# A change to a kernel

A Trainium2 kernel in raw Bass. Each change is traced through the code before it is run; then its result is given, and at the end why.

## The inputs

From the reference program:

~~~python
kernel_name = 'mk_xattn_ffn_d4_seqx_r8_2e6fd9'
~~~

The reference program's inputs, by name, type and shape:

~~~text
x: float32 [16, 128, 128]
ctx_1024: float32 [16, 128, 128]
mask_BxS2_bk0: bool [16, 128]
L0_xattn_wq: float32 [128, 128]
L0_xattn_bq: float32 [128]
L0_xattn_wk: float32 [128, 128]
L0_xattn_bk: float32 [128]
L0_xattn_wv: float32 [128, 128]
L0_xattn_bv: float32 [128]
L0_xattn_wo: float32 [128, 128]
L0_xattn_bo: float32 [128]
L0_ffn_w_r1: float32 [128, 32]
L0_ffn_b_r1: float32 [32]
L0_ffn_w_r2: float32 [32, 8]
L0_ffn_b_r2: float32 [8]
L0_ffn_w_h1: float32 [128, 32]
L0_ffn_b_h1: float32 [32]
L0_ffn_w_h2: float32 [32, 1]
L0_ffn_b_h2: float32 [1]
L0_ffn_expert_w1: float32 [8, 256, 64]
L0_ffn_expert_b1: float32 [8, 64]
L0_ffn_expert_w2: float32 [8, 64, 384]
L0_ffn_expert_b2: float32 [8, 384]
L0_ffn_w_s1: float32 [256, 64]
L0_ffn_b_s1: float32 [64]
L0_ffn_w_s2: float32 [64, 384]
L0_ffn_b_s2: float32 [384]
L0_ffn_shared_weight: float32 []
L0_ffn_w_f1: float32 [128, 256]
L0_ffn_b_f1: float32 [256]
L0_ffn_w_f2: float32 [256, 128]
L0_ffn_b_f2: float32 [128]
L0_ffn_integration_weight: float32 [128]
L0_ffn_mu: float32 [128]
L1_xattn_Wq: float32 [128, 128]
L1_xattn_bq: float32 [128]
L1_xattn_Wk: float32 [128, 128]
L1_xattn_bk: float32 [128]
L1_xattn_Wv: float32 [128, 128]
L1_xattn_bv: float32 [128]
L1_xattn_Wo: float32 [128, 128]
L1_xattn_bo: float32 [128]
L1_xattn_w1: float32 [64, 3]
L1_xattn_b1: float32 [64]
L1_xattn_w2: float32 [64, 64]
L1_xattn_b2: float32 [64]
L1_xattn_w3: float32 [1, 64]
L1_xattn_b3: float32 [1]
L1_ffn_router_w: float32 [128, 14]
L1_ffn_w1: float32 [14, 128, 256]
L1_ffn_b1: float32 [14, 256]
L1_ffn_w2: float32 [14, 256, 128]
L1_ffn_b2: float32 [14, 128]
L2_xattn_Wq1: float32 [128, 128]
L2_xattn_Wk1: float32 [128, 128]
L2_xattn_Wv1: float32 [128, 128]
L2_xattn_Wq2: float32 [128, 128]
L2_xattn_Wk2: float32 [128, 128]
L2_xattn_Wv2: float32 [128, 128]
L2_xattn_fc1_w: float32 [128, 128]
L2_xattn_fc1_b: float32 [128]
L2_xattn_fc2_w: float32 [128, 128]
L2_xattn_fc2_b: float32 [128]
L2_xattn_ln1_g: float32 [128]
L2_xattn_ln1_b: float32 [128]
L2_xattn_ln2_g: float32 [128]
L2_xattn_ln2_b: float32 [128]
L2_xattn_ln3_g: float32 [128]
L2_xattn_ln3_b: float32 [128]
L2_ffn_w_q: float32 [2048, 128]
L2_ffn_keys: float32 [8, 32, 2, 128]
L2_ffn_expert_down: float32 [1024, 128]
L2_ffn_expert_up: float32 [1024, 128]
L2_ffn_norm_w: float32 [128]
L3_xattn_Wq: float32 [128, 128]
L3_xattn_Wk: float32 [128, 128]
L3_xattn_Wv: float32 [128, 128]
L3_xattn_Wo: float32 [128, 128]
L3_xattn_bo: float32 [128]
L3_ffn_weight: float32 [128, 128]
L3_ffn_gate_w: float32 [8, 128]
L3_ffn_lora_U: float32 [8, 16, 128]
L3_ffn_lora_V: float32 [8, 128, 16]
~~~

## The kernel

This version passes the check below. Parts that the changes do not touch are left out, as marked.

~~~python
import concourse.bass as bass
from concourse import mybir
from contextlib import ExitStack, contextmanager
import math
F32 = mybir.dt.float32
BF16 = mybir.dt.bfloat16
U8 = mybir.dt.uint8
U32 = mybir.dt.uint32
ALU = mybir.AluOpType
ACT = mybir.ActivationFunctionType
AX = mybir.AxisListType
B, S, D = 16, 128, 128
NH, HD = 16, 8
P = 128
# ... lines 15 to 20 left out
SCORE_SCALE = float(HD) ** -0.5
MASKED = 100000.0
NEG = -1.0e30
# ... lines 24 to 26 left out
NCH = B * S // CH
@contextmanager
def cleared_semaphores(nc):
    taken = []
    def new_semaphore(name):
        taken.append(nc.alloc_semaphore(name=name))
# ... lines 33 to 36 left out
class Banks:
# ... lines 38 to 45 left out
    def bank(self, name):
        return self.banks[self.place[name][0]]
# ... lines 48 to 50 left out
    def wait_free(self, pe, name, i):
        k, value = self._value(name, i)
        pe.wait_ge(self.freed[k], value)
    def fill(self, ins, name):
        ins.then_inc(self.filled[self.place[name][0]], 1)
# ... lines 56 to 58 left out
    def free(self, ins, name):
        ins.then_inc(self.freed[self.place[name][0]], 1)
# ... lines 61 to 65 left out
        self.eng, self.sem, self.per_pass = eng, sem, per_pass
# ... lines 67 to 75 left out
class RowStats:
# ... lines 77 to 89 left out
    def scale(self, pool, first, last, rms=False, step=1):
# ... lines 91 to 125 left out
        self.row_stats.scale(pool, RowStats.KNOWN, B, rms=self.rms_gain is not None).then_inc(self.rstd_made, 1)
# ... lines 127 to 141 left out
            self.nc.tensor.transpose(self.banks[i][:, b % 4, :], self.xn[:, b, :], self.m["identity"][:, :]) \
# ... lines 143 to 161 left out
def first_layernorm(nc, m, tag, meanwhile):
    x, xnT, identity = m["x"], m["xnT"], m["identity"]
    with cleared_semaphores(nc) as new_semaphore, ExitStack() as ctx:
        def sem(name):
            return new_semaphore(f"{tag}_{name}")
# ... lines 167 to 199 left out
def cross_attention(nc, m, w, tag, meanwhile, masked_keys=False, causal=False, first=None, keys=None):
    if first is not None:
        first_layernorm(nc, m, tag + "_ln", first)
    x, xnT, ctxT, identity = m["x"], m["xnT"], m["ctxT"], m["identity"]
    kinds = range(2 * T) if keys is None else range(T, 2 * T)
    KINDS, AHEAD = len(kinds), 5 if keys is None else T
    with cleared_semaphores(nc) as new_semaphore, ExitStack() as ctx:
        def sb(name, shape):
            return ctx.enter_context(nc.sbuf_tensor(f"{tag}_{name}", shape, F32))
        def ps(name, shape):
            return ctx.enter_context(nc.psum_tensor(f"{tag}_{name}", shape, F32))
        def sem(name):
            return new_semaphore(f"{tag}_{name}")
# ... lines 213 to 255 left out
        ring = Banks(uses, [ps(f"ring{k}", [P, 4, S]) for k in range(3)], [sem(f"ring_filled{k}") for k in range(3)],
                     [sem(f"ring_freed{k}") for k in range(3)])
# ... lines 258 to 299 left out
        def _(pe):
            mm = nc.tensor.matmul
            def project(n):
# ... lines 303 to 309 left out
            def scores(b, c, half):
# ... lines 311 to 327 left out
                def rows(pair, g):
# ... lines 329 to 345 left out
            def flip(b):
# ... lines 347 to 362 left out
            def turn(c):
# ... lines 364 to 404 left out
        def _(act):
# ... lines 406 to 416 left out
            def exponentials(c, half):
# ... lines 418 to 421 left out
                nc.scalar.activation(probs[c % 2][:, 2 * pair:2 * pair + 2], scores2[:, :, :, :, :], ACT.Exp,
                                     scale=SCORE_SCALE).then_inc(exp_done, 1)
# ... lines 424 to 429 left out
            if masked_keys:
                for j in range(J):
                    nc.scalar.activation(key_mask[:, j, :, :], m["mask_bytes"][:, :, :].bitcast(U8), ACT.Identity,
                                         scale=w["mask_mult"][:, j:j + 1], bias=w["mask_add"][:, j:j + 1]) \
# ... lines 434 to 500 left out
def tempered_attention(nc, m, w, tag, meanwhile):
    x, xnT, ctxT, identity = m["x"], m["xnT"], m["ctxT"], m["identity"]
    KINDS, AHEAD = 4, 5
    PARTS = ((0, 12), (12, B))
    with cleared_semaphores(nc) as new_semaphore, ExitStack() as ctx:
        def sb(name, shape):
            return ctx.enter_context(nc.sbuf_tensor(f"{tag}_{name}", shape, F32))
        def ps(name, shape):
            return ctx.enter_context(nc.psum_tensor(f"{tag}_{name}", shape, F32))
        def sem(name):
            return new_semaphore(f"{tag}_{name}")
# ... lines 512 to 521 left out
        room = squares[1].rearrange("p g j t s -> p (g j t) s")
# ... lines 523 to 531 left out
        scores = [scores1, scores2]
# ... lines 533 to 599 left out
        def _(pe):
            mm = nc.tensor.matmul
            def project(n):
# ... lines 603 to 612 left out
            def measure(b, c, half):
# ... lines 614 to 625 left out
                def rows(pair, g):
# ... lines 627 to 643 left out
            def flip(b):
# ... lines 645 to 661 left out
            def turn_sums(c):
                pe.wait_ge(sums_stored, c + 1)
                nc.tensor.transpose(sums_ps[c % 2][:, 1, :], sums[:, :], identity[:, :]).then_inc(sums_turned, 1)
# ... lines 665 to 733 left out
            def turn(c):
# ... lines 735 to 798 left out
        def _(act):
            A = nc.scalar.activation
            def store(n):
# ... lines 802 to 806 left out
                else:
                    for j in range(J):
                        ins = A(k_heads[:, fours, t, j, :], source, ACT.Identity,
                                scale=m["parity"][:, j:j + 1], bias=w["bkj"][:, T * j + t:T * j + t + 1])
# ... lines 811 to 823 left out
            def store_means(part):
                act.wait_ge(sums_made, part + 1)
                for k, (mean, bias) in enumerate(((q_mean, w["bq"]), (k_mean, w["bk"]))):
                    for t in range(T):
                        n = B * (T * k + t)
                        ins = A(mean[:, t, batches(part)], net_ps[:, n:n + PARTS[part][1] - PARTS[part][0]], ACT.Identity,
                                scale=1.0 / S, bias=bias[:, t:t + 1])
# ... lines 831 to 845 left out
            def tempered_exponentials(c, pair):
# ... lines 847 to 849 left out
                A(probs[c % 2][:, 2 * pair:2 * pair + 2], scores[pair][:, :, :, :, :], ACT.Exp).then_inc(tempered_exped, 1)
# ... lines 851 to 890 left out
        def _(dve):
# ... lines 892 to 900 left out
            def shift(b):
                dve.wait_ge(max_flipped, b + 1)
                V.tensor_tensor(q_all[:, b, :, :], q_all[:, b, :, :],
                                side_ps[:, 0, :].unsqueeze(1).broadcast_to([P, T, S]), ALU.add).then_inc(q_shifted, 1)
# ... lines 905 to 908 left out
            def sum_rows(n):
                fours = slice(4 * (n // 2), 4 * (n // 2) + 4)
                if n % 2:
                    norm.wait_stored(dve, n // 2)
                    V.tensor_reduce(x_sums[:, fours], xnT[:, fours, :], AX.X, ALU.add).then_inc(rows_summed, 1)
                else:
                    V.tensor_reduce(ctx_sums[:, fours], ctxT[:, fours, :], AX.X, ALU.add).then_inc(rows_summed, 1)
# ... lines 916 to 946 left out
            def temper_queries(i):
                rows = q_all[:, 4 * i:4 * i + 4, :, :].rearrange("p b t s -> p (b t) s")
                factor = temper[:, 4 * i:4 * i + 4, :].rearrange("p b t -> p (b t)")
                V.tensor_tensor(rows, rows, factor.unsqueeze(2).broadcast_to([P, 4 * T, S]), ALU.mult).then_inc(q_tempered, 1)
# ... lines 951 to 1019 left out
def refine_experts(nc, m, w, tag, meanwhile):
    E, PAIRS, ITERS, DT = 8, 4, 2, 0.1
# ... lines 1022 to 1052 left out
    x, xnT, identity = m["x"], m["xnT"], m["identity"]
# ... lines 1054 to 1059 left out
    with cleared_semaphores(nc) as new_semaphore, ExitStack() as ctx:
        def sb(name, shape, dt=F32):
            return ctx.enter_context(nc.sbuf_tensor(f"{tag}_{name}", shape, dt))
        def sem(name):
            return new_semaphore(f"{tag}_{name}")
        def ps(name):
            return ctx.enter_context(nc.psum_tensor(f"{tag}_{name}", [P, CH], F32))
        def pair(name, shape, dt=F32):
# ... lines 1068 to 1141 left out
            def mm(out, lhs, rhs, start=True, stop=True):
                return nc.tensor.matmul(out, lhs, rhs, start=start, stop=stop)
# ... lines 1144 to 1247 left out
        def _(act):
# ... lines 1249 to 1292 left out
            A(sw_tanh[:, :], w["shared_weight"][:, :], ACT.Tanh, scale=0.5).then_inc(sw_made, 1)
            for i in range(NCH):
                norm.act(act, i)
            for n, it, c, g, r, part in steps():
# ... lines 1297 to 1314 left out
                if (r, part) == (1, BETA):
# ... lines 1316 to 1318 left out
                    for r_ in BRANCHES:
                        out = gated[BETA][r_][:, :]
                        A(out, out, ACT.Ln, bias=half[:, 0:1], scale=0.5).then_inc(logs_made, 1)
            stages(len(CONTROLS), 0)
        @block.vector
        def _(dve):
# ... lines 1325 to 1384 left out
            def answer(it, c):
                name, turn = f"refined_{it}{c}", turn_of("answer", it, c)
# ... lines 1387 to 1393 left out
                dve.wait_ge(x_set, turn + 1)
# ... lines 1395 to 1497 left out
def top1_experts(nc, m, w, tag, meanwhile, keys_ahead, values_ahead, last_keys, ahead_of):
    E, F2, GT = 14, 2, 4
    NT = B * S // P + E - 1
    NG = -(-NT // GT)
    LAG, RING, EARLY = 2, 5, 7
    W1, W2, B1, B2 = 0, F2 * P, 2 * F2 * P, 2 * F2 * P + F2
    x, xnT, identity = m["x"], m["xnT"], m["identity"]
    with cleared_semaphores(nc) as new_semaphore, ExitStack() as ctx:
        def sb(name, shape, dt=F32):
            return ctx.enter_context(nc.sbuf_tensor(f"{tag}_{name}", shape, dt))
        def sem(name):
# ... lines 1509 to 1515 stand in the diff
        in_row, steps, tiles, ends = sb("in_row", [P, E]), sb("over", [P, E, B]), sb("tiles", [P, E]), sb("ends", [P, E])
        offset, spread, place = sb("offset", [P, E]), sb("spread", [P, E, B]), sb("place", [P, B])
# ... lines 1518 to 1525 stand in the diff
        sorted_dram, y_dram = m["sorted_dram"], m["y_dram"]
        logits_ps, counts_ps = ps("logits_ps", [P, B, E]), ps("counts_ps", [P, 2, E])
        turn_ps = [ps(f"turn_ps{k}", [P, GT, P]) for k in range(2)]
        hidden_ps = [ps(f"hidden_ps{k}", [P, 4, P]) for k in range(2)]
        y_ps = [ps(f"y_ps{k}", [P, D]) for k in range(2)]
        logits_made, below_made, exps_made, in_row_made, counted = [
            sem(n) for n in ("logits_made", "below_made", "exps_made", "in_row_made", "counted")]
# ... lines 1533 to 1539 stand in the diff
        row_stats = RowStats(nc, m, new_semaphore, tag)
        norm = RowNorm(nc, m, new_semaphore, tag, rows, [turn_ps[0][:, :, :], turn_ps[1][:, :, :]] +
                       [hidden_ps[0][:, :, :], hidden_ps[1][:, :, :]], sb("away", [P, B]))
        ahead_made, ahead_stored, scattered_early = sem("ahead_made"), sem("ahead_stored"), sem("scattered_early")
        second, last = ahead_of
        ahead = [("keys", i, 0) for i in range(NCH)] + [("values", i, 0) for i in range(NCH)]
        ahead += [("last", i, t) for i in range(NCH) for t in range(T)]
        ahead_banks = [hidden_ps[0], hidden_ps[1], turn_ps[1]]
        block = ctx.enter_context(nc.Block())
        def group(g):
            return slice(GT * g, min(GT * g + GT, NT))
        @block.sync
        def _(sp):
            meanwhile(sp)
            sp.wait_ge(scattered_early, 16 * EARLY)
            sp.wait_ge(scattered, 16 * (B - EARLY))
# ... lines 1556 to 1587 stand in the diff
            mm = nc.tensor.matmul
            for i in range(NCH + 1):
                if i < NCH:
# ... lines 1591 to 1597 left out
            mm(counts_ps[:, 1, :], m["ones_sq"][:, :], in_row[:, :], start=True, stop=True)
            mm(counts_ps[:, 0, :], w["before"][:, :], in_row[:, :], start=True, stop=True).then_inc(counted, 1)
            for n, (kind, i, t) in enumerate(ahead):
                if n >= 3:
                    pe.wait_ge(ahead_stored, n - 2)
                if n == 2 * NCH:
                    pe.wait_ge(scattered_early, 16 * EARLY)
                bank, batches = ahead_banks[n % 3], slice(4 * i, 4 * i + 4)
                if kind == "keys":
                    ins = mm(bank[:, :, :], second["Wk2"][:, :], m["ctxT"][:, batches, :], start=True, stop=True)
                elif kind == "values":
# ... lines 1609 to 1613 left out
            def turn(g):
                pe.wait_ge(loaded[g], 16)
                if g == 1:
                    pe.wait_ge(ahead_stored, len(ahead))
# ... lines 1618 to 1624 stand in the diff
                pe.wait_ge(xs_stored, j // GT + 1)
                if j >= 2:
# ... lines 1627 to 1629 left out
                for f in range(F2):
                    ins = mm(hidden_ps[j % 2][:, f, :], held[j % RING][:, W1 + P * f:W1 + P * f + P],
                             xs[j // GT % 2][:, j % GT, :], start=True, stop=True)
                ins.then_inc(hidden_made, 1)
            def second_half(j):
                pe.wait_ge(gelu_made, F2 * (j + 1))
                if j >= 2:
                    pe.wait_ge(y_stored, j - 1)
# ... lines 1638 to 1651 left out
        def _(act):
# ... lines 1653 to 1657 left out
            for n, (kind, i, t) in enumerate(ahead):
                act.wait_ge(ahead_made, n + 1)
                bank, batches = ahead_banks[n % 3], slice(4 * i, 4 * i + 4)
                if kind == "last":
                    for j in range(J):
                        ins = A.activation(last_keys[:, batches, t, j, :], bank[:, :, :], ACT.Identity,
                                           scale=m["parity"][:, j:j + 1], bias=last["bk"][:, T * j + t:T * j + t + 1])
# ... lines 1665 to 1667 left out
            for j in range(NT):
# ... lines 1669 to 1671 left out
                for f in range(F2):
                    A.activation(hidden[j % 4][:, f, :], hidden_ps[j % 2][:, f, :], ACT.Gelu,
                                 bias=held[j % RING][:, B1 + f:B1 + f + 1]).then_inc(gelu_made, 1)
        @block.vector
        def _(dve):
# ... lines 1677 to 1679 left out
                return a.rearrange("p e b -> p b e")
            def each_expert(a):
# ... lines 1682 to 1687 stand in the diff
            V.tensor_tensor(below[:, :, :], logits_ps[:, :, :], each_expert(best[:, :]), ALU.subtract).then_inc(below_made, 1)
            dve.wait_ge(below_made, 1)
            own(V.scalar_tensor_tensor(rank[:, :, :], below[:, :, :], 0.0,
                                       w["from_last"][:, :].unsqueeze(1).broadcast_to([P, B, E]), ALU.is_ge, ALU.mult))
            own(V.tensor_reduce(first[:, :], rank[:, :, :], AX.X, ALU.max))
            own(V.tensor_tensor(by_batch(hot[:, :, :]), rank[:, :, :], each_expert(first[:, :]), ALU.is_equal))
            V.tensor_reduce(in_row[:, :], hot[:, :, :], AX.X, ALU.add).then_inc(in_row_made, 1)
# ... lines 1695 to 1702 left out
            own(V.scalar_tensor_tensor(offset[:, :], offset[:, :], float(P), counts_ps[:, 0, :], ALU.mult, ALU.add))
            own(V.tensor_tensor(offset[:, 1:E], offset[:, 1:E], running[:, 0:E - 1, B - 1], ALU.subtract))
            own(V.tensor_tensor(spread[:, :, :], running[:, :, :], each_batch(offset[:, :]), ALU.add))
            own(V.tensor_tensor(spread[:, :, :], spread[:, :, :], hot[:, :, :], ALU.mult))
            own(V.tensor_reduce(place[:, :], by_batch(spread[:, :, :]), AX.X, ALU.add))
            V.tensor_scalar(place_u[:, :], place[:, :], -1.0, None, ALU.add).then_inc(placed, 1)
            own(V.tensor_tensor(past[:, :, :], m["iota128"][:, 0:NT].unsqueeze(2).broadcast_to([P, NT, E]),
                                ends[:, :].unsqueeze(1).broadcast_to([P, NT, E]), ALU.is_ge))
            own(V.tensor_reduce(tile_f[:, :], past[:, :, :], AX.X, ALU.add))
            V.tensor_scalar(tile_u[:, 0:NT], tile_f[:, :], float(E - 1), None, ALU.min).then_inc(tiles_known, 1)
            dve.wait_ge(exps_made, 1)
# ... lines 1714 to 1725 stand in the diff
                    store_turned(j // GT + 1)
                if j >= LAG:
# ... lines 1728 to 1735 stand in the diff
                dve.wait_ge(added, 4 * i + 4)
                row_stats.take(dve, 4 * i, 4 * i + 4)
def gated_lora(nc, m, w, tag, meanwhile):
    E, R = 8, 16
    x, xnT, identity = m["x"], m["xnT"], m["identity"]
    with cleared_semaphores(nc) as new_semaphore, ExitStack() as ctx:
        def sb(name, shape):
            return ctx.enter_context(nc.sbuf_tensor(f"{tag}_{name}", shape, F32))
        def ps(name, shape):
            return ctx.enter_context(nc.psum_tensor(f"{tag}_{name}_ps", shape, F32))
# ... lines 1746 to 1750 left out
        flip_ps, out_ps = ps("flip", [P, 4, S]), [ps(f"out{k}", [P, 4, S]) for k in range(2)]
# ... lines 1752 to 1755 left out
        norm = RowNorm(nc, m, new_semaphore, tag, sb("xn", [P, B, D]), [out_ps[0][:, :, :], out_ps[1][:, :, :],
# ... lines 1757 to 1805 left out
        def _(dve):
# ... lines 1807 to 1817 left out
            V.tensor_tensor(below[:, :, :], gate_ps[:, :, 0:E], each_gate(neg_top), ALU.add).then_inc(below_made, 1)
# ... lines 1819 to 1822 left out
            for i in range(NCH):
                dve.wait_ge(projected, i + 1)
                V.tensor_tensor(low[i].rearrange("p q e r -> p (q e) r"),
                                low_ps[i].rearrange("p q (e r) -> p (q e) r", r=R),
                                gate[:, 4 * i:4 * i + 4, :].rearrange("p q e -> p (q e)").unsqueeze(2)
                                .broadcast_to([P, 4 * E, R]), ALU.mult).then_inc(low_made, 1)
            for i in range(NCH):
                add(i)
def two_attentions(nc, m, w, tag, meanwhile, fold_of, keys_ahead, values_ahead):
# ... lines 1832 to 1838 stand in the diff
             sorted((n + SKEW * c, c, name, a) for n, (name, a) in enumerate(STAGES) for c in range(NCH))]
    with cleared_semaphores(nc) as new_semaphore, ExitStack() as ctx:
        def sb(name, shape, dt=F32):
            return ctx.enter_context(nc.sbuf_tensor(f"{tag}_{name}_sb", shape, dt))
        def sem(name):
            return new_semaphore(f"{tag}_{name}")
        def ps(name):
            return ctx.enter_context(nc.psum_tensor(f"{tag}_{name}", Q4, F32))
        def chunk(name, shape=Q4, dt=F32):
            return [sb(f"{name}{c}", shape, dt) for c in range(NCH)]
        def room(n):
            spare = m["spare"][:, m["fold"].shape[1]:]
            return [spare[:, (NCH * n + c) * 4 * S:(NCH * n + c + 1) * 4 * S].rearrange("p (q s) -> p q s", q=4)
                    for c in range(NCH)]
        rows = sb("rows", [P, B, D])
        qT, kT, v, z, sT = chunk("qT"), chunk("kT"), chunk("v"), chunk("z"), chunk("sT")
        probs, probsT, hid = qT, kT, qT
# ... lines 1856 to 1863 stand in the diff
        var_eps, rstd = chunk("var_eps", [P, 4]), chunk("rstd", [P, 4])
        neg_mean, shift = chunk("neg_mean", [P, 4]), chunk("shift", [P, 4])
        last_b = sb("last_b", [P, D])
        uses = {"project": ("q", "k"), "values": ("v",), "flip": ("flip",), "pv": ("pv",),
                "turn": ("turned",), "widen": ("hid",), "narrow": ("fc",)}
        made_ahead = [("k", 1), ("v", 1)]
        work = Banks([(use, a, c) for name, a, c in ORDER for use in uses.get(name, ()) if (use, a) not in made_ahead], [ps(f"work{k}") for k in range(3)],
                     [sem(f"work_filled{k}") for k in range(3)], [sem(f"work_freed{k}") for k in range(3)])
        scores = Banks([(a, c) for name, a, c in ORDER if name == "scores"], [ps(f"scores{k}") for k in range(4)],
# ... lines 1873 to 1880 stand in the diff
        row_stats, fold_made = RowStats(nc, m, new_semaphore, tag), sem("fold_made")
        norm = RowNorm(nc, m, new_semaphore, tag, rows, [scores.banks[c][:, :, :] for c in range(NCH)],
# ... lines 1883 to 1885 left out
        def wide(row):
            return row[:, :].unsqueeze(1).broadcast_to(Q4)
# ... lines 1888 to 1893 left out
        def _(pool):
# ... lines 1895 to 1900 left out
            def keep_residual(a, c):
# ... lines 1902 to 1904 left out
                TT(out, out, wide(last_b) if a else wide(w["ln1_b"]), ALU.add).then_inc(res_made[c], 1)
# ... lines 1906 to 1918 left out
        def _(pe):
# ... lines 1920 to 1936 left out
            for name, a, c in ORDER:
# ... lines 1938 to 1948 left out
                elif name == "values":
                    if not a:
                        product("v", a, c, [(quarter(q), source[:, q, :], w["Wv1"][:, :]) for q in range(4)])
                elif name == "scores":
# ... lines 1953 to 1978 stand in the diff
                elif name == "pv":
                    work.wait_freed(pe, ("flip", a, c), 0)
                    if not a:
                        work.wait_freed(pe, ("v", a, c), 0)
                    product("pv", a, c, [(quarter(q), probsT[c][:, q, :], values[a][c][:, q, :]) for q in range(4)])
                elif name == "turn":
                    pe.wait_ge(normed[c], a + 1)
                    transposed("turned", a, c, z[c])
                elif name == "widen":
# ... lines 1988 to 1992 left out
            counts.wait_freed(pe, (1, NCH - 1), 0)
# ... lines 1994 to 1999 left out
        def _(act):
# ... lines 2001 to 2004 left out
            for name, a, c in ORDER:
# ... lines 2006 to 2014 left out
                elif name == "exp":
                    act.wait_ge(neg_max_made[c], a + 1)
# ... lines 2017 to 2028 left out
                elif name == "turn":
                    use = ("turned", a, c)
                    work.wait_filled(act, use, 0)
                    work.free(A.activation(sT[c][:, :, :], work.bank(use)[:, :, :], ACT.Identity,
                                           scale=w[f"ln{a + 1}_gain"][:, 0:1], bias=w[f"ln{a + 1}_shift"][:, 0:1]), use)
                elif name == "widen":
                    use = ("hid", a, c)
                    work.wait_filled(act, use, 0)
                    work.free(A.activation(hid[c][:, :, :], work.bank(use)[:, :, :], ACT.Relu, bias=w["fc1_b"][:, 0:1]), use)
            act.wait_ge(fold_made, 1)
            A.copy(m["fold"][:, :], counts.bank((1, NCH - 1)).rearrange("p a s -> p (a s)"))
        @block.vector
# ... lines 2041 to 2055 stand in the diff
                own(V.tensor_reduce(raw_max[c][:, :], scores.bank((a, c))[:, :, :], AX.X, ALU.max, negate=True))
                V.tensor_scalar(neg_max[c][:, :], raw_max[c][:, :], SCORE_SCALE, None, ALU.mult) \
                    .then_inc(neg_max_made[c], 1)
            def weigh(a, c):
                use = ("pv", a, c)
                scores.wait_freed(dve, (a, c), 0)
# ... lines 2062 to 2091 left out
                V.tensor_tensor(xs, xs, z[c][:, :, :], ALU.add).then_inc(added, 1)
                dve.wait_ge(added, c + 1)
                row_stats.take(dve, 4 * c, 4 * c + 4)
# ... lines 2095 to 2103 stand in the diff
                    weigh(a, c)
                elif name == "narrow":
                    narrow(a, c)
                elif name == "stats":
                    statistics(a, c)
                elif name == "add":
                    add(a, c)
def product_keys(nc, m, w, tag, meanwhile):
    H, K, GB, TERMS = 8, 32, 4, 4
    KK, WORK = K // GB, 4
    FAR = 1.0e30
    x, xnT, identity = m["x"], m["xnT"], m["identity"]
    with cleared_semaphores(nc) as new_semaphore, ExitStack() as ctx:
        def sb(name, shape):
            return ctx.enter_context(nc.sbuf_tensor(f"{tag}_{name}_sb", shape, F32))
        def sem(name):
            return new_semaphore(f"{tag}_{name}")
        def ps(name, shape):
            return ctx.enter_context(nc.psum_tensor(f"{tag}_{name}", shape, F32))
        spare, taken = m["spare"], [m["fold"].shape[1]]
# ... lines 2124 to 2134 left out
        others, top = carve([H, K]), carve([H, 2, 8])
# ... lines 2136 to 2168 left out
        def bank(use):
            return work_ps[place[use] % WORK]
        def wait_free(eng, use):
            n = place[use]
            if n >= WORK:
                eng.wait_ge(work_freed[n % WORK], n // WORK)
        def fill(ins, use):
            ins.then_inc(work_filled[place[use] % WORK], 1)
        def wait_filled(eng, use):
            eng.wait_ge(work_filled[place[use] % WORK], place[use] // WORK + 1)
        def free(ins, use):
            ins.then_inc(work_freed[place[use] % WORK], 1)
# ... lines 2181 to 2188 left out
        def _(pe):
# ... lines 2190 to 2217 left out
            def project_out(g):
# ... lines 2219 to 2221 left out
                for k in range(K):
                    for j in range(4):
                        rows = slice(K * j, K * j + K)
# ... lines 2225 to 2256 left out
        def _(act):
# ... lines 2258 to 2268 left out
            def spread(b):
# ... lines 2270 to 2274 left out
                for u in range(4):
                    rows = slice(K * u, K * u + K)
                    A.copy(blocks[rows, :, u, :], right_t[rows, :, :]).then_inc(blocks_made, 1)
# ... lines 2278 to 2301 left out
        def _(pool):
# ... lines 2303 to 2310 left out
            for b in range(B):
# ... lines 2312 to 2314 left out
                TT(pairs[:, :, 0:16].rearrange("p h (a c) -> p h a c", a=2),
                   top[:, :, 0, 0:2].unsqueeze(3).broadcast_to([P, H, 2, 8]),
                   top[:, :, 1, :].unsqueeze(2).broadcast_to([P, H, 2, 8]), ALU.add).then_inc(pairs_made, 1)
                TT(pairs[:, :, 16:28].rearrange("p h (a c) -> p h a c", a=6),
                   top[:, :, 0, 2:8].unsqueeze(3).broadcast_to([P, H, 6, 2]),
                   top[:, :, 1, 0:2].unsqueeze(2).broadcast_to([P, H, 6, 2]), ALU.add).then_inc(pairs_made, 1)
# ... lines 2321 to 2323 left out
                TT(factors[:, 1, :, 0:2 * K].rearrange("p h (f k) -> p h f k", k=K),
                   wide(second_sim[b % 2][:, :, :]), each(top[:, :, 0, 0:2]), ALU.add).then_inc(sums_made, 1)
                pool.wait_ge(parts_made, b + 1)
                TT(factors[:, 0, :, 2 * K:4 * K].rearrange("p h (f k) -> p h f k", k=K),
                   wide(others[:, :, :]), each(top[:, :, 1, 0:2]), ALU.add).then_inc(sums_made, 1)
# ... lines 2329 to 2337 left out
        def _(dve):
# ... lines 2339 to 2381 left out
            def turn(b):
# ... lines 2383 to 2415 left out
def bf16(constant):
    import numpy as np
    bits = np.ascontiguousarray(constant, np.float32).view(np.uint32) >> 16
    return np.ascontiguousarray(bits.astype(np.uint16)).view(np.float32)
def _layout(a):
# ... lines 2421 to 2426 left out
    neg = np.where(p[None, :] > p[:, None], NEG, 0.0)
# ... lines 2428 to 2468 left out
    full = MASKED / SCORE_SCALE
# ... lines 2470 to 2480 left out
GROUPS = ("l0", "l0f", "l1", "l1f", "l2", "l2f", "l2u", "l3", "l3f")
# ... lines 2482 to 2500 left out
def _layout_ffn(a, out):
# ... lines 2502 to 2505 left out
    E = 8
# ... lines 2507 to 2543 left out
    out["l1f_experts"] = np.concatenate([
        a["L1_ffn_w1"].transpose(1, 0, 2), a["L1_ffn_w2"].reshape(14, 2, P, P).transpose(2, 0, 1, 3).reshape(P, 14, 256),
# ... lines 2546 to 2558 stand in the diff
        out[f"l2_ln{n}_gain"] = a[f"L2_xattn_ln{n}_g"][:, None]
        out[f"l2_ln{n}_shift"] = a[f"L2_xattn_ln{n}_b"][:, None]
    out["l2_fc1_b"] = a["L2_xattn_fc1_b"][:, None]
# ... lines 2562 to 2568 left out
IN_PLACE_OF = {"l2f": "l0f", "l2u": "l1f", "l3": "l0"}
def build(nc, dram, where, out):
    with ExitStack() as ctx:
        m, group, loaded = {}, {}, {}
        for n, d in dram.items():
# ... lines 2574 to 2579 left out
            group[n] = ctx.enter_context(nc.sbuf_tensor(n + "_in", shape, d.dtype))
        for late, early in IN_PLACE_OF.items():
            group[late] = group[early]
        for n, d in dram.items():
            loaded[n] = ctx.enter_context(nc.semaphore(n + "_loaded"))
            if n not in GROUPS + ("common", "first"):
                m[n] = group[n]
        by_group = {g: {} for g in GROUPS}
        for name, (g, first, shape) in where.items():
# ... lines 2589 to 2599 left out
            else:
                by_group[g][name[len(g) + 1:]] = ap
        by_group["l2f"].update(by_group["l2u"])
        m["l1f_room"] = group["l1f"][:, :]
        m["spare"] = group["l1f"][:, dram["l2u"].shape[1]:]
        m["fold"] = m["spare"][:, 0:512]
        m["xnT"] = ctx.enter_context(nc.sbuf_tensor("xnT", [P, B, S], F32))
        for name, per_batch in (("row_stats", [6]), ("row_mean_var", [2]), ("row_var_eps", []), ("row_rstd", [])):
            m[name] = ctx.enter_context(nc.sbuf_tensor(name, [P, B] + per_batch, F32))
# ... lines 2609 to 2619 stand in the diff
                index = (slice(None), slice(0, dram[n].shape[1])) + tuple(slice(None) for _ in dram[n].shape[2:])
                partitions = slice(0, dram[n].shape[0])
                sp.dma_start(group[n][(partitions,) + index[1:]], dram[n]).then_inc(loaded[n], 16)
        def wait(sp, *names):
            for n in names:
                sp.wait_ge(loaded[n], 16)
# ... lines 2626 to 2634 left out
        run = [
            ("l0_xattn", cross_attention, "l0", dict(masked_keys=True, first=rest), lambda sp: wait(sp, "l0f")),
            ("l0_ffn", refine_experts, "l0f", {}, lambda sp: (load(sp, "l3"), wait(sp, "l1", "l2", "l3"))),
            ("l1_xattn", tempered_attention, "l1", {}, lambda sp: (load(sp, "l1f", "l2f"), wait(sp, "l1f"), fill_slots(sp))),
            ("l1_ffn", top1_experts, "l1f", {}, lambda sp: wait(sp, "l2f")),
            ("l2_xattn", two_attentions, "l2", dict(fold_of=by_group["l2f"]), lambda sp: (load(sp, "l2u"), wait(sp, "l2u"))),
# ... lines 2641 to 2645 left out
        for name, layer, tag, options, meanwhile in run:
            if name == "l1_ffn":
                ahead["last_keys"] = ctx.enter_context(nc.sbuf_tensor("last_keys", [P, B, T, J, S], F32))
                brief = ctx.enter_context(ExitStack())
                ahead["keys_ahead"], ahead["values_ahead"] = [
                    brief.enter_context(nc.sbuf_tensor(n, [P, B, S], F32)) for n in ("keys_ahead", "values_ahead")]
# ... lines 2652 to 2676 left out
~~~

## The check

Each version is built for the chip and then run in the instruction-level simulator with its race detector on. The run must end, and the outputs must be finite and agree with the reference within bounds. A version can fail by a data race, a semaphore race, a deadlock, NaN or inf, wrong values, a read of memory that it has not written, or a refusal by the build. The simulator fills memory that was never written with NaN and refuses most reads of bytes that still belong to an earlier tile.

## Change 1, to the kernel above

~~~diff
--- before.py
+++ after.py
@@ -1509,7 +1509,8 @@
             return new_semaphore(f"{tag}_{name}")
         def ps(name, shape):
             return ctx.enter_context(nc.psum_tensor(f"{tag}_{name}", shape, F32))
-        rows = sb("rows", [P, B, D])
+        numbered = sb("rows", [P, B, D + 1])
+        rows = numbered[:, :, 0:D]
         best, below, exps = sb("best", [P, B]), sb("below", [P, B, E]), sb("exps", [P, B, E])
         rank, first = sb("rank", [P, B, E]), sb("first", [P, B])
         hot, running = sb("hot", [P, E, B]), sb("running", [P, E, B])
@@ -1518,8 +1519,8 @@
         place_u = sb("place_u", [P, B], U32)
         past, tile_f, tile_u = sb("past", [P, NT, E]), sb("tile_f", [P, NT]), sb("tile_u", [P, 32], U32)
         total, weight = sb("total", [P, B]), sb("weight", [P, B])
-        sorted_sb = sb("sorted", [P, NT, D])
-        y_sb = sorted_sb
+        sorted_sb, token_u = sb("sorted", [P, NT, D + 1]), sb("token_u", [P, 32], U32)
+        y_sb = sorted_sb[:, :, 0:D]
         xs = [sb(f"xs{k}", [P, GT, P]) for k in range(2)]
         held = [sb(f"held{k}", [P, B2 + D]) for k in range(RING)]
         hidden = [sb(f"hidden{k}", [P, F2, P]) for k in range(4)]
@@ -1533,7 +1534,7 @@
         placed, tiles_known, scattered = sem("placed"), sem("tiles_known"), sem("scattered")
         loaded = [sem(f"loaded{g}") for g in range(NG)]
         turned, xs_stored, hidden_made, gelu_made = [sem(n) for n in ("turned", "xs_stored", "hidden_made", "gelu_made")]
-        fetched = sem("fetched")
+        fetched, numbers_kept, numbers_made = sem("fetched"), sem("numbers_kept"), sem("numbers_made")
         y_made, y_stored, y_written = sem("y_made"), sem("y_stored"), sem("y_written")
         gathered = [sem(f"gathered{i}") for i in range(NCH)]
         dve_step, added = sem("dve_step"), sem("added")
@@ -1556,32 +1557,23 @@
             for g in range(NG):
                 sp.dma_start(sorted_sb[:, group(g), :],
                              sorted_dram.rearrange("(j p) d -> p j d", p=P)[:, group(g), :]).then_inc(loaded[g], 16)
-            for g in range(NG):
-                sp.wait_ge(y_stored, group(g).stop)
-                sp.dma_start(y_dram.rearrange("(j p) d -> p j d", p=P)[:, group(g), :],
-                             y_sb[:, group(g), :]).then_inc(y_written, 16)
-            sp.wait_ge(y_written, 16 * NG)
+            sp.wait_ge(y_written, 16 * NT)
+            for i in range(NCH):
+                sp.dma_start(rows[:, 4 * i:4 * i + 4, :],
+                             y_dram[0:B * S].rearrange("(p b) d -> p b d", b=B)[:, 4 * i:4 * i + 4, :]).then_inc(gathered[i], 16)
         @block.gpsimd
         def _(pool):
             norm.pool(pool)
             pool.wait_ge(placed, 1)
+            pool.wait_ge(numbers_kept, 1)
             for b in range(B):
                 nc.gpsimd.indirect_dma_start(sorted_dram[:, :], bass.IndirectOffsetOnAxis(ap=place_u[:, b:b + 1], axis=0),
-                                             rows[:, b, :], None).then_inc(scattered_early if b < EARLY else scattered, 16)
-            pool.wait_ge(tiles_known, 1)
+                                             numbered[:, b, :], None).then_inc(scattered_early if b < EARLY else scattered, 16)
             for j in range(NT):
-                e = pool.value_load(tile_u[0:1, j:j + 1], min_val=0, max_val=E - 1)
-                if j >= RING:
-                    pool.wait_ge(y_stored, j - RING + 1)
-                nc.gpsimd.tensor_copy(held[j % RING][:, :], w["experts"][:, bass.ds(e, 1), :].rearrange("p a f -> p (a f)")) \
-                    .then_inc(fetched, 1)
-            pool.wait_ge(scattered_early, 16 * EARLY)
-            pool.wait_ge(scattered, 16 * (B - EARLY))
-            pool.wait_ge(y_written, 16 * NG)
-            for b in range(B):
-                nc.gpsimd.indirect_dma_start(rows[:, b, :], None, y_dram[:, :],
-                                             bass.IndirectOffsetOnAxis(ap=place_u[:, b:b + 1], axis=0)) \
-                    .then_inc(gathered[b // 4], 16)
+                pool.wait_ge(numbers_made, j // GT + 1)
+                pool.wait_ge(y_stored, j + 1)
+                nc.gpsimd.indirect_dma_start(y_dram[:, :], bass.IndirectOffsetOnAxis(ap=token_u[:, j:j + 1], axis=0),
+                                             y_sb[:, j, :], None).then_inc(y_written, 16)
             row_stats.scale_known(pool)
         @block.tensor
         def _(pe):
@@ -1618,7 +1610,7 @@
                 if g >= 2:
                     pe.wait_ge(xs_stored, g - 1)
                 for j in range(group(g).start, group(g).stop):
-                    ins = nc.tensor.transpose(turn_ps[g % 2][:, j % GT, :], sorted_sb[:, j, :], identity[:, :])
+                    ins = nc.tensor.transpose(turn_ps[g % 2][:, j % GT, :], sorted_sb[:, j, 0:D], identity[:, :])
                 ins.then_inc(turned, 1)
             def first_half(j):
                 pe.wait_ge(fetched, j + 1)
@@ -1682,6 +1674,7 @@
                 return a.unsqueeze(2).broadcast_to([P, B, E])
             def each_batch(a):
                 return a.unsqueeze(2).broadcast_to([P, E, B])
+            V.tensor_copy(numbered[:, :, D], w["token"][:, :]).then_inc(numbers_kept, 1)
             norm.dve(dve)
             dve.wait_ge(logits_made, 1)
             own(V.tensor_reduce(best[:, :], logits_ps[:, :, :], AX.X, ALU.max))
@@ -1714,12 +1707,22 @@
             own(V.tensor_reduce(total[:, :], exps[:, :, :], AX.X, ALU.add))
             own(V.reciprocal(weight[:, :], total[:, :]))
             dve.wait_ge(tiles_known, 1)
+            def fetch(j):
+                e = dve.value_load(tile_u[0:1, j:j + 1], min_val=0, max_val=E - 1)
+                if j >= RING:
+                    dve.wait_ge(y_stored, j - RING + 1)
+                V.tensor_copy(held[j % RING][:, :], w["experts"][:, bass.ds(e, 1), :].rearrange("p a f -> p (a f)")) \
+                    .then_inc(fetched, 1)
             def store_turned(g):
+                dve.wait_ge(loaded[g], 16)
+                V.tensor_copy(token_u[:, group(g)], sorted_sb[:, group(g), D]).then_inc(numbers_made, 1)
                 dve.wait_ge(turned, g + 1)
                 if g >= 2:
                     dve.wait_ge(hidden_made, GT * (g - 1))
                 n = group(g).stop - group(g).start
                 V.tensor_copy(xs[g % 2][:, 0:n, :], turn_ps[g % 2][:, 0:n, :]).then_inc(xs_stored, 1)
+            for j in range(RING - LAG):
+                fetch(j)
             store_turned(0)
             for j in range(NT + LAG):
                 if j < NT and j % GT == 1 and j // GT + 1 < NG:
@@ -1728,8 +1731,10 @@
                     dve.wait_ge(y_made, j - LAG + 1)
                     V.tensor_tensor(y_sb[:, j - LAG, :], y_ps[(j - LAG) % 2][:, :],
                                     held[(j - LAG) % RING][:, B2:B2 + D], ALU.add).then_inc(y_stored, 1)
+                if j < NT - RING + LAG:
+                    fetch(j + RING - LAG)
             for i in range(NCH):
-                dve.wait_ge(gathered[i], 64)
+                dve.wait_ge(gathered[i], 16)
                 for b in range(4 * i, 4 * i + 4):
                     V.scalar_tensor_tensor(x[:, b, :], rows[:, b, :], weight[:, b:b + 1], x[:, b, :], ALU.mult, ALU.add) \
                         .then_inc(added, 1)
@@ -1832,7 +1837,7 @@
     x, xnT, ctxT, identity = m["x"], m["xnT"], m["ctxT"], m["identity"]
     Q4 = [P, 4, S]
     SKEW = 1
-    ATTEND = ("project", "values", "scores", "length", "mask", "top", "exp", "flip", "pv", "stats", "scale", "turn")
+    ATTEND = ("project", "values", "scores", "mask", "top", "exp", "flip", "pv", "stats", "scale", "turn")
     STAGES = [(name, a) for a in range(2) for name in ATTEND]
     STAGES += [("widen", 2), ("narrow", 2), ("stats", 2), ("scale", 2), ("add", 2)]
     ORDER = [(name, a, c) for _, c, name, a in
@@ -1856,8 +1861,8 @@
         keys = [kT, [keys_ahead[:, 4 * c:4 * c + 4, :] for c in range(NCH)]]
         values = [v, [values_ahead[:, 4 * c:4 * c + 4, :] for c in range(NCH)]]
         res = [[rows[:, 4 * c:4 * c + 4, :] for c in range(NCH)], room(0), room(1)]
-        nonzero, length = chunk("nonzero", [P, 4]), chunk("length", [4, 1])
-        neg = chunk("neg", [4, S], BF16)
+        nonzero, length = [room(1)[c][:, 0, :] for c in range(NCH)], chunk("length", [P, 1])
+        neg = chunk("neg", Q4, BF16)
         raw_max, neg_max = chunk("raw_max", [P, 4]), chunk("neg_max", [P, 4])
         sums, inv = chunk("sums", [P, 4]), chunk("inv", [P, 4])
         stats, mean_var = chunk("stats", [P, 4, 6]), chunk("mean_var", [P, 4, 2])
@@ -1873,8 +1878,7 @@
                        [sem(f"scores_filled{k}") for k in range(4)], [sem(f"scores_freed{k}") for k in range(4)])
         counts = Banks([(a, c) for name, a, c in ORDER if name == "scores"], [ps("counts")],
                        [sem("counts_filled")], [sem("counts_freed")])
-        nonzero_made, length_made, neg_made, neg_max_made = [
-            [sem(f"{n}{c}") for c in range(NCH)] for n in ("nonzero_made", "length_made", "neg_made", "neg_max_made")]
+        neg_made, neg_max_made = [[sem(f"{n}{c}") for c in range(NCH)] for n in ("neg_made", "neg_max_made")]
         eps_added, rstd_made, normed, res_made = [
             [sem(f"{n}{c}") for c in range(NCH)] for n in ("eps_added", "rstd_made", "normed", "res_made")]
         shifted, added = sem("shifted"), sem("added")
@@ -1953,26 +1957,21 @@
                     work.wait_freed(pe, ("q", a, c), 0)
                     if not a:
                         work.wait_freed(pe, ("k", a, c), 0)
+                    counts.wait_free(pe, (a, c), 0)
+                    for q in range(4):
+                        ins = mm(counts.bank((a, c))[32 * q:32 * q + 32, 0, :], qT[c][:, q, 0:32], keys[a][c][:, q, :],
+                                 start=True, stop=True)
+                    counts.fill(ins, (a, c))
                     scores.wait_free(pe, (a, c), 0)
                     bank = scores.bank((a, c))
                     for q in range(4):
                         mm(bank[:, q, :], qT[c][:, q, :], keys[a][c][:, q, :], start=(q == 0), stop=False)
                     if a == 0:
                         mm(bank[:, :, :], m["ident_bf"][:, :], m["future_bf"][:, :, :], start=False, stop=False)
-                    counts.wait_free(pe, (a, c), 0)
-                    for q in range(4):
-                        ins = mm(counts.bank((a, c))[:, 0, q:q + 1], keys[a][c][:, q, :], qT[c][:, q, 0:1], start=True, stop=True)
-                    counts.fill(ins, (a, c))
-                elif name == "length":
-                    pe.wait_ge(nonzero_made[c], a + 1)
-                    mm(counts.bank((a, c))[0:4, 1, 0:1], nonzero[c][:, :], m["ones_sq"][:, 0:1],
-                       start=True, stop=True).then_inc(length_made[c], 1)
                 elif name == "mask":
                     pe.wait_ge(neg_made[c], a + 1)
-                    bank = scores.bank((a, c))
-                    for q in range(4):
-                        ins = mm(bank[:, q, :], m["pick_bf"][0:4, q, :], neg[c][:, :], start=False, stop=(q == 3))
-                    scores.fill(ins, (a, c))
+                    scores.fill(mm(scores.bank((a, c))[:, :, :], fold_of["first_rows_bf"][:, :], neg[c][:, :, :],
+                                   start=False, stop=True), (a, c))
                 elif name == "flip":
                     scores.wait_freed(pe, (a, c), 0)
                     transposed("flip", a, c, probs[c])
@@ -2041,15 +2040,12 @@
         def _(dve):
             V = nc.vector
             own = Chain(dve, dve_step, 0)
-            def count(a, c):
+            def mask_beyond_length(a, c):
                 counts.wait_filled(dve, (a, c), 0)
-                V.tensor_scalar(nonzero[c][:, :], counts.bank((a, c))[:, 0, 0:4], 0.0, None, ALU.not_equal) \
-                    .then_inc(nonzero_made[c], 1)
-            def measure_length(a, c):
-                dve.wait_ge(length_made[c], a + 1)
-                counts.free(V.tensor_copy(length[c][:, :], counts.bank((a, c))[0:4, 1, 0:1]), (a, c))
+                counts.free(V.tensor_scalar(nonzero[c][:, :], counts.bank((a, c))[:, 0, :], 0.0, None, ALU.not_equal), (a, c))
                 counts.wait_freed(dve, (a, c), 0)
-                V.tensor_scalar(neg[c][:, :], m["iota128"][0:4, :], length[c][:, 0:1], NEG, ALU.is_ge, ALU.mult) \
+                own(V.tensor_reduce(length[c][:, :], nonzero[c][:, :], AX.X, ALU.add))
+                V.tensor_scalar(neg[c][:, :, :], fold_of["key_of_row"][:, :, :], length[c][:, 0:1], NEG, ALU.is_ge, ALU.mult) \
                     .then_inc(neg_made[c], 1)
             def top(a, c):
                 scores.wait_filled(dve, (a, c), 0)
@@ -2095,9 +2091,7 @@
             norm.dve(dve)
             for name, a, c in ORDER:
                 if name == "scores":
-                    count(a, c)
-                elif name == "length":
-                    measure_length(a, c)
+                    mask_beyond_length(a, c)
                 elif name == "top":
                     top(a, c)
                 elif name == "pv":
@@ -2546,13 +2540,18 @@
         a["L1_ffn_b1"].reshape(14, 2, P).transpose(2, 0, 1), np.broadcast_to(a["L1_ffn_b2"][None], (P, 14, P))], axis=2)
     out["l1f_before"] = (p[:, None] < p[None, :]).astype(f)
     out["l1f_steps"] = np.broadcast_to(float(P) * np.arange(B, dtype=f), (P, B))
+    out["l1f_token"] = (B * p[:, None] + np.arange(B)[None, :]).astype(f)
+    out["l1f_slot_fill"] = np.concatenate([np.eye(P), B * S + p[:, None]], axis=1).astype(f)
     out["l1f_from_last"] = np.broadcast_to(14 - np.arange(14, dtype=f), (P, 14))
     out["l3f_weight"] = a["L3_ffn_weight"].T
     out["l3f_gate"] = a["L3_ffn_gate_w"].T
     out["l3f_down"] = a["L3_ffn_lora_U"].reshape(P, P).T
     out["l3f_up"] = a["L3_ffn_lora_V"].transpose(0, 2, 1).reshape(P, P)
     out["iota128"] = np.broadcast_to(np.arange(P, dtype=f), (P, P))
-    out["pick_bf"] = bf16(np.broadcast_to(np.eye(4)[:, :, None], (4, 4, P)))
+    out["l2f_first_rows_bf"] = bf16(np.broadcast_to(p[:, None] % 32 == 0, (P, P)))
+    key_of_row = np.full((P, 4, P), -1.0, f)
+    key_of_row[32 * np.arange(4), np.arange(4)] = np.arange(P)
+    out["l2f_key_of_row"] = key_of_row
     for n in ("Wq1", "Wk1", "Wv1", "Wq2", "Wk2", "Wv2", "fc1_w", "fc2_w"):
         out["l2_" + n] = a["L2_xattn_" + n]
     for n in (1, 2):
@@ -2609,11 +2608,11 @@
         stored = ctx.enter_context(nc.semaphore("stored"))
         slots_filled = ctx.enter_context(nc.semaphore("slots_filled"))
         slots = B * S + 13 * P
-        m["sorted_dram"] = nc.dram_tensor("sorted_rows", [slots, D], F32).ap()
-        m["y_dram"] = nc.dram_tensor("expert_rows", [slots, D], F32).ap()
+        m["sorted_dram"] = nc.dram_tensor("sorted_rows", [slots, D + 1], F32).ap()
+        m["y_dram"] = nc.dram_tensor("expert_rows", [B * S + P, D], F32).ap()
         def fill_slots(sp):
             sp.dma_start(m["sorted_dram"].rearrange("(j p) d -> p j d", p=P),
-                         m["identity"][:, :].unsqueeze(1).broadcast_to([P, slots // P, D])).then_inc(slots_filled, 16)
+                         by_group["l1f"]["slot_fill"].unsqueeze(1).broadcast_to([P, slots // P, D + 1])).then_inc(slots_filled, 16)
             sp.wait_ge(slots_filled, 16)
         def load(sp, *names):
             for n in names:
~~~

### Trace

1. The diff in order.
 - `rows` becomes columns 0:128 of `numbered` [P,16,129].
 - `sorted_sb` becomes [P,29,129] with `y_sb` its columns 0:128, and `token_u` [P,32] U32 is added.
 - Semaphores `numbers_kept` and `numbers_made` are added.
 - SP no longer stores y groups. It waits `y_written` at 16*29 = 464 and issues four plain loads into `rows`.
 - Pool no longer copies expert weights or gathers. It scatters 29 y tiles through `token_u`.
 - PE transposes `sorted_sb[:, j, 0:D]`.
 - DVE writes the token column, fetches weights, converts numbers, and waits `gathered` at 16.
 - In `two_attentions` the "length" stage goes, `nonzero` moves to `room(1)`, `neg` grows to Q4, the count matmuls are transposed, and the mask becomes one matmul.
 - Constants `token`, `slot_fill`, `first_rows_bf` and `key_of_row` are added, `pick_bf` removed, and the DRAM shapes and slot fill change.

2. Numbers in the rows. `l1f_token` at (p,b) is 16p+b, copied into `numbered[:, :, D]`; `numbers_kept` guards the scatter. Norm output lands in columns 0:128 and `placed` guards it as before. The scatter moves 129 floats to a 129-wide `sorted_dram`. Is each slot defined? `fill_slots` writes all 29*128 = 3712 slots with an identity row plus 2048+p, after `wait(sp, "l1f")`, and waits 16. Every slot therefore holds finite data and an index of at most 2175, inside the 2176 rows of `y_dram`.

3. Token conversion. `store_turned(g)` waits `loaded[g]` 16, then copies column D to `token_u`. g=0 covers 0..3, g=3 covers 12..15, g=7 covers 28 only. Pool tile j waits `numbers_made` j//4+1: tile 0 needs 1, tile 14 needs 4, tile 28 needs 8, the final total. The add writes columns 0:128 only, so column D survives. fp32 holds 2175 exactly.

4. Weight fetch on DVE. Before the loop `fetch(0..2)` runs; trip j fetches j+3 while j < 26, so the last is 28. Trip 0 fetches 3 with no wait. Trip 2 adds tile 0 and fetches 5 into slot 0, waiting `y_stored` 1, just issued by that add. Trip 14 adds tile 12, fetches 17 into slot 2 (tile 12's slot), and waits 13, the count after tile 12. Trip 25 fetches 28 and waits 24, the count after tile 23. Could PE or ACT still read the slot? The add waited `y_made` for that tile, which follows its gelu and second matmul, so those readers are finished. The add's own read of `held` follows `y_made`, itself downstream of `fetched`.

5. Can the new DVE duty form a cycle? When trip j waits `y_made` j-1, fetches through j+2 are issued, so `first_half` of tile j-2 has its weights. `store_turned` at trip 13 (g=4) waits `hidden_made` 12, while fetches through 15 are issued. Pool never delays DVE here: nothing in DVE's tile loop waits on `y_written`. `value_load` on DVE follows `dve.wait_ge(tiles_known, 1)`. No cycle appears in the printed lines; part of PE's main loop is left out.

6. Return path. SP waits 464 on `y_written`, the full total of 29 scatters, so the partial-increment hazard of shared DMA semaphores (the Trainium skill's DMA page) does not apply. It waited both scatter totals earlier, so overwriting `rows` is safe. Every token sits in exactly one slot, so `y_dram[0:2048]` is fully written and `(p b)` matches 16p+b. Each load has its own semaphore and adds exactly 16.

7. Do the y scatters overlap in DRAM? Real tokens are unique. Padding slot p of any tile names row 2048+p, unique inside one DMA. But two experts with partial final tiles both normally have padding at p=127, and unused tiles pad every p. Pool waits `y_stored` between scatters, not `y_written`. The DMA page states that two DMAs through one engine have unordered writes. So rows 2048..2175 receive writes that nothing orders. No line reads those rows, since SP reads only 0:2048, hence values cannot change. Whether it is reported depends on how data-dependent destinations are compared. The passing code already leaves 16 scatters through the same full AP `sorted_dram[:, :]` unordered, which shows no whole-tensor comparison across them, but those landed on distinct rows. This stays an open risk of B.

8. Count matmuls. For q=0..3 the output is `counts` partitions 32q..32q+31, columns 0:128, with stationary `qT[c][:, q, 0:32]` (K=128, M=32). Starts 0, 32, 64, 96 are legal column tiles. Does one start clear another result? The PSUM page makes the zero region bank times written quadrant, so the four are separate. All 128 partitions are written before DVE reads [P,128].

9. Mask arithmetic. Row 32q of `nonzero` is query 0 against every key, and its reduction is the length. `key_of_row` has 0..127 in block q of row 32q and -1 elsewhere; lengths are at least 0, so the rest yields zero. `first_rows_bf` sums rows 0, 32, 64, 96 into every output row, giving block q its own mask. N is 4*128 = 512 fp32, one bank, with `start=False`: it adds where the score matmuls set bits in all four blocks. Dropping the old four matmuls also drops the `stop=(q == 3)` handling, now `stop=True` on the one.

10. Ordering there. `nonzero` is written with `counts.free`, and `wait_freed` precedes the reduce; `own` precedes the read of `length`. Does the a=1 write of `neg` meet PE's read? `top(0,c)` waited scores filled by that mask matmul, earlier on DVE. `room(1)` is `res[2]`, used as the a=2 residual, produced only after (1,c) scores, mask and pv, so the alias is dead by then. PE waits `counts` free for the preceding use, which DVE frees in its earlier ORDER position; no cycle.

11. Operands and space. `neg` is bf16 in SBUF and the matmul pair is bf16 by bf16. l2f is awaited during `l1_ffn`, before use. The code that views `_bf` names inside a group is left out, as is any other use of `pick_bf`. Growth is about 3 KiB for `neg` and 580 bytes for l1f, less 1 KiB; the total cannot be formed.

12. Weighing: no certain fault follows. The riskiest new access is the repeated padding rows in `y_dram`; values are closed by `y_dram[0:B * S]`, while its report as a race is only possible. Space and the unseen `_bf` handling come after. The forecast is a pass, with a data race as the main alternative.

Verdict before the run: it passes the check (chance of passing: 69 in 100).

### Result

The version failed with a data race.

~~~text
RaceCondition: Single-core race (core 0)
WRITE(expert_rows) without proper synchronization with prior op WRITE(expert_rows) that updates l1f_y_written to 32, but this WRITE only waited on l1f_y_written >= 0 since its last clear or decrement (68 increments before that are not counted). Both are SDMA packets (numbered per (queue, engine) ring, over the whole run, in the order their producers registered them): prior is packet #17 on SWDGE queue 0 (qPoolDynamic) engine 7; current is packet #19 on SWDGE queue 0 (qPoolDynamic) engine 7: same ring (engine 7), but no packet from #17 up to (not including) #19 carries DMB or WB, and a bit on t [cut]
Prior Instruction I-7175 :  PL DMACopy out=[dt.float32@expert_rows_set:[[128, 2176], [1, 128]]] in=[dt.float32@l1f_sorted_set+129:[[3741, 128], [1, 128]], dt.uint32@l1f_token_u_set+1:[[32, 128], [1, 1]], R[Pool_last_index_7173]] queue=qPoolDynamic mode=Copy oob_is_err=True cce_op=AluOpType.bypass single_packet=False ant_dge_precooked=False  update:S[l1f_y_written]+=16
Current Instruction I-7185 :  PL DMACopy out=[dt.float32@expert_rows_set:[[128, 2176], [1, 128]]] in=[dt.float32@l1f_sorted_set+387:[[3741, 128], [1, 128]], dt.uint32@l1f_token_u_set+3:[[32, 128], [1, 1]], R[Pool_last_index_7183]] queue=qPoolDynamic mode=Copy oob_is_err=True cce_op=AluOpType.bypass single_packet=False ant_dge_precooked=False  update:S[l1f_y_written]+=16
~~~

## Trying a fix

Step 7 found it. `l1f_token_u_set+1` and `+3` identify tiles 1 and 3, whose padding shares `expert_rows` rows; tile 1 completes at 32, tile 3 waited for 0. The text is cut. Waiting for all earlier scatters is smaller than providing distinct padding rows per tile.

~~~diff
--- before.py
+++ after.py
@@ -1571,4 +1571,6 @@
                                              numbered[:, b, :], None).then_inc(scattered_early if b < EARLY else scattered, 16)
             for j in range(NT):
+                if j:
+                    pool.wait_ge(y_written, 16 * j)
                 pool.wait_ge(numbers_made, j // GT + 1)
                 pool.wait_ge(y_stored, j + 1)
~~~

Before tile j, exactly j scatters can have raised `y_written`, so 16*j means that all of them have landed, on every engine. SP's total stays 464. No printed DVE tile-loop line waits for Pool, so no cycle forms. No storage is added. The remaining risk is a second fault in the new mask or the weight fetch, which the early race may have hidden; a pass is more likely. Chance of passing: 83 in 100.

The patched version passed the check.

The run confirms the cause; the patched version was not run on a chip. The patch orders the colliding writes but adds more order than needed: each scatter now waits for all earlier ones, including those to token rows, which are unique. That no cycle forms rested partly on PE and ScalarE lines that are left out; the run, which ended, bears it out. Another place to mend is the padding number from `slot_fill`, which could differ per tile if `y_dram` had a padding row for each slot.

## Why change 1 failed

Within one ring of one DMA engine, a later packet's write is not ordered after an earlier packet's write, and nothing is ordered across engines; the Trainium skill's DMA page leaves the completion semaphore as the ordering a kernel has. Before the change no rows were shared: SP stored each group of `y_sb` to its own slots of `y_dram`.

On a chip the outputs would not be harmed: SP reads only `y_dram[0:B * S]`, whose rows each have one writer. Only the checker objects.

The trace in hindsight. Step 7 found the exact conflict, then called the report open, and step 12 called it "only possible".

The evidence in step 7 pointed the other way. The passing kernel issues 16 scatters through the same full `sorted_dram[:, :]` with no wait between them. They pass because `place_u` gives each token its own slot. That fits a comparison of the rows actually addressed, under which repeated rows are reported. That nobody reads the rows closes the question of values, not a write-against-write race.

A count makes the overlap certain. There are 3712 - 2048 = 1664 padding slots for 128 rows, and one tile names no row twice, so tiles share rows whatever the routing.

Step 11's growth list omits 308 bytes per partition: 64 for `numbered`, 116 for `sorted_sb`, 128 for `token_u`. This did not matter: the patched version keeps all three and passes.

To carry over. When a change sends padding entries of several unordered scatter DMAs to dump rows, check across all the DMAs that no two name the same row; more padding entries than distinct rows means that some do. Rows that nobody reads still need one writer each, or an order between their writers, such as a completion wait, to pass this race check.
